# A change to a kernel

A Trainium2 kernel in raw Bass. Each change is traced through the code before it is run; then its result is given, and at the end why.

## The inputs

From the reference program:

~~~python
kernel_name = 'mk_seq_preln_d1_jaxref_r8_1cd66c'
~~~

The reference program's inputs, by name, type and shape:

~~~text
L0_attn_x: float32 [16, 256, 128]
L0_attn_Wq: float32 [8, 128, 128]
L0_attn_bq: float32 [8, 128]
L0_attn_Wk: float32 [8, 128, 128]
L0_attn_bk: float32 [8, 128]
L0_attn_Wv: float32 [8, 128, 128]
L0_attn_bv: float32 [8, 128]
L0_attn_Wo: float32 [8, 128, 128]
L0_attn_bo: float32 [8, 128]
L0_attn_g1: float32 [8, 128]
L0_attn_be1: float32 [8, 128]
L0_attn_g2: float32 [8, 128]
L0_attn_be2: float32 [8, 128]
L0_attn_W1: float32 [8, 128, 512]
L0_attn_c1: float32 [8, 512]
L0_attn_W2: float32 [8, 512, 128]
L0_attn_c2: float32 [8, 128]
L0_attn_gf: float32 [128]
L0_attn_bef: float32 [128]
L0_ffn_gamma: float32 [128]
L0_ffn_beta: float32 [128]
L0_ffn_router_w: float32 [8, 128]
L0_ffn_W1: float32 [8, 128, 512]
L0_ffn_W2: float32 [8, 512, 128]
~~~

## The kernel

This version passes the check below. Parts that the changes do not touch are left out, as marked.

~~~python
from contextlib import ExitStack
import numpy as np
import concourse.bass as bass
from concourse import mybir
F32 = mybir.dt.float32
F32R = mybir.dt.float32r
ALU = mybir.AluOpType
ACT = mybir.ActivationFunctionType
AX = mybir.AxisListType
P = 128
LAYERS = 8
EXPERTS = 8
HEADS, HEAD = 16, 8
FF = 4
HALVES = 8
T = 4
N = T * P
SLOTS = HALVES // 2
# ... lines 19 to 33 left out
PAIR_TOKENS = 2 * N
GROUP_OF = {p: g for g, ps_ in enumerate(GROUPS) for p in ps_}
REGION = [PAIR_TOKENS * len(ps_) for ps_ in GROUPS]
BLOCKS = [2 * PAIR_TOKENS * len(ps_) // P + EXPERTS - 1 for ps_ in GROUPS]
GROUP_ROWS = [EXPERTS * REGION[g] + (EXPERTS - 1) * P for g in range(len(GROUPS))]
GROUP_BASE = [sum(GROUP_ROWS[:g]) for g in range(len(GROUPS))]
XROWS = sum(GROUP_ROWS)
# ... lines 41 to 47 stand in the diff
ENTRIES, LEAD = 4, 3
PAIR_BLOCKS = 2 * PAIR_TOKENS // P
# ... lines 50 to 52 left out
FIRST = [sum(STAGE[:p]) for p in range(PAIRS)]
N_BLOCKS = sum(STAGE)
SECOND_GROUP = FIRST[GROUPS[1][0]]
EARLY = 2 * len(GROUPS[0])
STAGE_OF = [p for p in range(PAIRS) for _ in range(STAGE[p])]
# ... lines 58 to 61 left out
R_G1, R_B1, R_C2 = 3, 4, 5
R_BK = 6
# ... lines 64 to 73 stand in the diff
SWAP = (LAYERS - 1) * SLOTS - 1
ORDER[SWAP], ORDER[SWAP + 1] = ORDER[SWAP + 1], ORDER[SWAP]
def layer_at(l, s):
    return ORDER[l * SLOTS + s][0]
def half_at(l, s, h):
    return 2 * ORDER[l * SLOTS + s][1] + h
def begins_layer(l, s):
    return [k for k, _ in ORDER].index(layer_at(l, s)) == l * SLOTS + s
def final(l, s):
    return layer_at(l, s) == LAYERS - 1
def resid_upto(l, s, h):
    l, p = ORDER[l * SLOTS + s]
    return HALVES + (2 * ORDER.index((l - 1, p)) + h + 1 if l else 2 * p + h + 1 - HALVES)
def flips_upto(i, h):
    return HALVES + 2 * sum(k < LAYERS - 1 for k, _ in ORDER[:i]) + h + 1
def flipped_upto(l, s, h):
    return flips_upto(l * SLOTS + s, h)
# ... lines 91 to 101 stand in the diff
        def sb(name, shape, dt=F32):
            return ctx.enter_context(nc.sbuf_tensor(name, shape, dt))
        def sem(name):
            return ctx.enter_context(nc.semaphore(name))
# ... lines 106 to 109 left out
        def ps(b):
            return bank[b // 2][:, b % 2, :]
        x_all = sb("x_all", [P, HALVES, T, P])
        res_a = sb("res_a", [P, HALVES, T, P])
        xt_hi = sb("xt_hi", [P, HALVES, N], F32R)
        xt_lo = sb("xt_lo", [P, HALVES, N], F32R)
# ... lines 116 to 154 left out
        s2 = [sb(f"s2{h}", [P, T, P]) for h in two]
# ... lines 156 to 179 left out
        n_std = [sb(f"n_std{p}", [P, 2 * T]) for p in range(PAIRS)]
        n_shift = [sb(f"n_shift{p}", [P, 2 * T]) for p in range(PAIRS)]
# ... lines 182 to 188 stand in the diff
        ex = sb("ex", [P, 2 * T, EXPERTS + 1])
        rest = sb("rest", [P, 2 * T, EXPERTS])
# ... lines 191 to 223 left out
        pad = sb("pad", [P, 1, XW])
        xblk = [sb(f"xblk{k}", [P, XW]) for k in range(RING)]
        y_row = sb("y_row", [P, YB], I32)
        xs = nc.dram_tensor("xs", (XROWS, XW), F32, kind="Internal").ap()
        ys = nc.dram_tensor("ys", (2 * TOKENS, P), F32, kind="Internal").ap()
        def w1_slot(k):
            if k < 2 or k == 7:
                return third_w1 if k == 7 else (raw_w1, scaled_w1)[k]
# ... lines 232 to 237 stand in the diff
            if k < 2 * T:
                return kt[k // T][:, k % T, :]
# ... lines 240 to 242 left out
        def loaded(u, k):
            return (xt_hi, xt_lo)[k][:, u].bitcast(F32).rearrange("p (t n) -> p t n", t=T)
        x_in = [sem(f"x_in{u}") for u in range(HALVES)]
        col_in, row_in, router_in = sem("col_in"), sem("row_in"), sem("router_in")
# ... lines 247 to 254 stand in the diff
        gain_done, gain1_done = sem("gain_done"), sem("gain1_done")
        boff_done, bias_mm, bias_done = sem("boff_done"), sem("bias_mm"), sem("bias_done")
        q_mm, kvp_mm, kvm_mm, att_mm, attt_mm = (sem(n) for n in ("q_mm", "kvp_mm", "kvm_mm", "att_mm", "attt_mm"))
# ... lines 258 to 263 stand in the diff
        s1_done, stat1_done, mv1_done, x1_done, x1_lo_done = (sem(n) for n in ("s1_done", "stat1_done", "mv1_done", "x1_done", "x1_lo_done"))
        s2_done, stat2_done, mv2_done, x2_done, xt_lo_done = (sem(n) for n in ("s2_done", "stat2_done", "mv2_done", "x2_done", "xt_lo_done"))
        var1_done, pow1_done, rstd1_done = sem("var1_done"), sem("pow1_done"), sem("rstd1_done")
        var2_done, pow2_done, rstd2_done = sem("var2_done"), sem("pow2_done"), sem("rstd2_done")
        resf_mul, resf_done, resa_mul, resa_done = (sem(n) for n in ("resf_mul", "resf_done", "resa_mul", "resa_done"))
# ... lines 269 to 272 left out
        ft_mm, xnt_done = sem("ft_mm"), sem("xnt_done")
# ... lines 274 to 277 left out
        filled, w2_all_in = sem("filled"), sem("w2_all_in")
# ... lines 279 to 283 left out
        y_in = [sem(f"y_in{k}") for k in range(1 + HALVES - EARLY)]
# ... lines 285 to 287 left out
        LAST = LAYERS - 1
        def times(k, ring, n):
            return (n - k + ring - 1) // ring if n > k else 0
        def flip_bank(u):
            return 4 + u % 2 if u < 4 else (0, 3)[u % 2]
# ... lines 293 to 295 left out
        block = ctx.enter_context(nc.Block())
        @block.sync
# ... lines 298 to 331 stand in the diff
            sp.dma_start(col[:, :], cols).then_inc(col_in, 16)
            load_raw(0)
            sp.dma_start(x_all[:, 1], x[1]).then_inc(x_in[1], 16)
            load_rows(0, 0)
            for u in range(2, HALVES):
                sp.dma_start(x_all[:, u], x[u]).then_inc(x_in[u], 16)
# ... lines 338 to 348 stand in the diff
            def load_end_rows():
                for kind, to, summed in ((R_GIN, end_gin, LAST), (R_BIN, end_bin, LAST), (R_G1, end_g1, LAYERS)):
# ... lines 351 to 366 stand in the diff
            sp.dma_start(w2_all[:, :, :, :], w2[LAYERS:LAYERS + EXPERTS].rearrange("e (c p) n -> p e c n", p=P)
                         ).then_inc(w2_all_in, 16)
            experts, starts = {}, {}
            def load_entries(b):
# ... lines 371 to 375 left out
                for table_of, values, most_of in ((expert_of, experts, EXPERTS - 1), (start_of, starts, XROWS - P)):
                    _, got = nc.values_load_multi_w_load_instructions(
                        table_of[p][0:1, at:at + n], [mybir.EngineType.SP], min_val=0, max_val=most_of)
                    values.update(zip(range(b, b + n), got))
            def load_weights(b):
                if (b - FIRST[STAGE_OF[b]]) % ENTRIES == 0:
                    load_entries(b)
                if b == 0:
                    wait(sp, w1_split, LAYERS * 8)
                    wait(sp, bias_mm, LAYERS * 8)
                elif 2 <= b < 6:
                    sp.wait_ge(outer_done, b - 1)
                elif b == 6:
                    sp.wait_ge(resf_done, upto(LAST, 3, 0))
                    sp.wait_ge(t1_mm, upto(LAST, 3, 0))
                elif b == 7:
                    sp.wait_ge(w2_mm, upto(LAST, 3, 1))
# ... lines 393 to 396 left out
            def load_block(b):
# ... lines 398 to 406 left out
                sp.dma_start(xblk[b % RING][:, :], xs[bass.ds(starts.pop(b), P), :]).then_inc(block_in[b % RING], 16)
                if at + LEAD < STAGE[p]:
                    load_weights(b + LEAD)
            def load_results(u):
# ... lines 411 to 414 left out
                if u == 0:
                    sp.wait_ge(kvp_mm, upto(LAST, 3, 1))
# ... lines 417 to 433 left out
            sp.wait_ge(out_done, 16 * HALVES)
        @block.gpsimd
        def _(pool):
# ... lines 437 to 461 left out
            g.memset(pad[:, :, :], 0.0).then_inc(const_step, 1)
# ... lines 463 to 466 left out
            g.memset(var[0][:, :], 0.0).then_inc(const_done, 1)
            def router_constants():
# ... lines 469 to 485 left out
                g.iota(token_row[:, :, :], pattern=[[TOKENS, 2], [P, HALVES * T]], base=0, channel_multiplier=1
                       ).then_inc(const_step, 1)
# ... lines 488 to 536 stand in the diff
            def inv_std2(l, s, h):
                inv_std(2 + h, mv2_done, var2_done, pow2_done, rstd2_done, upto(l, s, h, base=8),
                        x2_done, upto(l, s - 1, h, base=8))
            def rows_of(kind, ring):
                return row[:, ring:ring + 1, kind, :].to_broadcast([P, T, P])
            def sum_rows(l, ring):
                wait(pool, row_in, l * 16 + 16)
                for kind, other in ((R_BIN, R_BO), (R_B1, R_C2)):
                    r = row[:, ring, kind, :]
# ... lines 546 to 555 stand in the diff
                offset_resid(l, s, h)
            def scale_resid(l, s, h):
                u = half_at(l, s, h)
# ... lines 559 to 571 stand in the diff
                g.tensor_scalar(r_sc[:, :], r_raw[:, :], col[:, C_GAMMA:C_GAMMA + 1], 0.0, ALU.mult, ALU.add).then_inc(r_prep, 1)
                wait(pool, bias_mm, LAYERS * 8)
                wait(pool, boff_done, LAYERS * 8)
# ... lines 575 to 577 left out
            def start_resid(u):
                pool.wait_ge(x2_done, u + 1)
# ... lines 580 to 592 left out
            wait(pool, rows_summed, 8)
            for u in range(HALVES // 2):
                start_resid(u)
            def offset_input(u):
                if u == 0:
                    pool.wait_ge(bef_in, 16)
                pool.wait_ge(x2_done, u + 1)
# ... lines 600 to 616 left out
            def slot(l, ring, s, first, last):
                p1, p2 = not first or s >= 1, not first or s >= 2
# ... lines 619 to 650 left out
                    resid_a(l, s - 2, 1)
                if first and s == 0:
# ... lines 653 to 659 stand in the diff
                    for u in range(4 * s - 8, 4 * s - 4):
                        offset_input(u)
            def scatter(p, i):
# ... lines 663 to 669 stand in the diff
                g.indirect_dma_start(
                    out=xs, out_offset=bass.IndirectOffsetOnAxis(ap=slot_i[p][:, k, at:at + 1], axis=0),
                    in_=xrow[u % XROW][:, k, t, :], in_offset=None).then_inc(sent[u % XROW], 16)
            def send_block(b):
                pool.wait_ge(y_done, b + 1)
                g.indirect_dma_start(
                    out=ys, out_offset=bass.IndirectOffsetOnAxis(ap=y_row[:, b % YB:b % YB + 1], axis=0),
# ... lines 677 to 699 left out
        def _(act):
            a = nc.scalar
            def load_table(func, column, loaded, count):
                wait(act, loaded, count)
                a.activation(warm[:, column:column + 1], ones[:, 0:1], func).then_inc(loaded, 1)
            def phi_q(l, s, h):
                of = layer_at(l, s)
# ... lines 707 to 713 stand in the diff
            def phi_k(l, s, h):
# ... lines 715 to 719 left out
            def split_x1(l, s, h):
                wait(act, t1_mm, upto(l, s, h))
                wait(act, w1_mm, upto(l, s - 1, h, per=FF))
                a.activation(x1_hi[h][:, :], ps(7 if h == 0 else 0), ACT.Copy).then_inc(x1_hi_done, 1)
            def gelu(l, s, h):
                lw = layer_at(l, s)
                if l == 0:
                    wait(act, resa_done, HALVES)
# ... lines 728 to 734 stand in the diff
                wait(act, attt_mm, upto(l, s, h))
# ... lines 736 to 744 stand in the diff
                                       scale=rstd[i][:, t:t + 1])
                ins.then_inc(tile_sem, 1)
# ... lines 747 to 753 stand in the diff
            def norm2(l, s, h):
                wait(act, rstd2_done, upto(l, s, h, base=8))
                scale_rows(2 + h, s2[h], s2[h], x2_done)
            def last_norm2(s, h):
                act.wait_ge(rstd2_done, upto(LAST, s, h, base=8))
# ... lines 759 to 762 left out
                ins.then_inc(x2_done, 1)
# ... lines 764 to 766 left out
            def start_split(u):
                wait(act, t2_mm, u + 1)
                a.activation(xt_hi[:, u], ps(START_BANK[u]), ACT.Copy).then_inc(xt_hi_done, 1)
            act.wait_ge(raw_in, 32)
            a.activation(this_qkv[:, 0, :], raw_qkv[:, :], ACT.Copy).then_inc(qkv_split, 4)
# ... lines 772 to 777 left out
            def slot(l, s, first, last):
                p1, p2 = not first or s >= 1, not first or s >= 2
# ... lines 780 to 802 left out
                if p2:
# ... lines 804 to 807 left out
                copy_att(l, s, 1)
# ... lines 809 to 815 stand in the diff
                    norm2(l, s - 2, 1)
                load_table(ACT.Exp, 1, exp_table, l * SLOTS + s)
                if flips:
                    split_xt(l, s - 2, 1)
                if first and s == 0:
# ... lines 821 to 831 left out
            def token_copy(u):
                act.wait_ge(xn_done, (u + 1) * T)
                a.activation(xrow[u % XROW][:, 1, :, 0:P], xrow[u % XROW][:, 0, :, 0:P], ACT.Copy).then_inc(xrow_done, 1)
# ... lines 835 to 847 left out
            def silu(b):
                act.wait_ge(up_mm, b + 1)
                wait(act, down_mm, b - 1)
                a.activation(hid[b % 2][:, 0, :], ps(4 + b % 2), ACT.Silu).then_inc(up_done, 1)
# ... lines 852 to 856 left out
            act.wait_ge(const_done, 1)
# ... lines 858 to 878 left out
            for b in range(N_BLOCKS):
# ... lines 880 to 908 left out
                elif b in range(61, 61 + 2 * HALVES, 2):
                    keep_sum((b - 61) // 2)
        @block.vector
        def _(dve):
            d = nc.vector
            stats = [0]
            def moments(i, src, stats, mvs, count):
# ... lines 916 to 922 stand in the diff
            def keys_values(l, s, h):
                ring = layer_at(l, s) % 2
                wait(dve, kvp_mm, upto(l, s, h))
                wait(dve, kvm_mm, upto(l, s - 1, h))
                for half in two:
                    b = (1, 4)[h] + half
                    src = ps(b).rearrange("p (t n) -> p t n", t=2)
# ... lines 930 to 937 left out
                ins.then_inc(v_done, 1)
            def queries(l, s, h):
                wait(dve, q_exp, upto(l, s, h))
                wait(dve, att_mm, upto(l, s - 1, h))
                d.scalar_tensor_tensor(out=qt[h][:, :], in0=ps(3 * h), scalar=bq_one[:, bass.ds(layer_at(l, s), 1)],
                                       in1=eq[h][:, :], op0=ALU.add, op1=ALU.max).then_inc(qt_done, 1)
# ... lines 944 to 947 left out
            def mask_kv(l, s, h):
# ... lines 949 to 953 left out
                d.tensor_tensor(kv[h][:, :, P:KVW], src[:, :, P:P + 1].to_broadcast([P, 2, HEADS]),
                                mask[:, P:KVW].unsqueeze(1).to_broadcast([P, 2, HEADS]), ALU.mult).then_inc(kv_done, 1)
# ... lines 956 to 970 left out
            def add_res1(l, s, h):
                u = half_at(l, s, h)
                wait(dve, wo_mm, upto(l, s, h))
                wait(dve, resa_done, resid_upto(l, s, h))
                wait(dve, t1_mm, upto(l, s - 1, h))
                wait(dve, resf_mul, upto(l, s - 1, h))
                d.tensor_tensor(s1[h][:, :, :], ps(7 - h).rearrange("p (t n) -> p t n", t=T), res_a[:, u],
                                ALU.add).then_inc(s1_done, 1)
            def moments1(l, s, h):
                wait(dve, s1_done, upto(l, s, h))
                wait(dve, rstd1_done, upto(l, s - 1, h))
                moments(h, s1[h], stat1_done, mv1_done, upto(l, s, h))
            def lo_x1(l, s, h):
                wait(dve, x1_hi_done, upto(l, s, h))
                wait(dve, w1_mm, upto(l, s - 1, h, per=FF))
                d.tensor_tensor(x1_lo[h][:, :], ps(7 if h == 0 else 0), x1_hi[h][:, :].bitcast(F32),
                                ALU.subtract).then_inc(x1_lo_done, 1)
# ... lines 988 to 995 stand in the diff
                    wait(dve, resa_mul, upto(l, s - 1, h))
                d.tensor_tensor(s2[h][:, :, :], ps(down_bank(l, s, h)).rearrange("p (t n) -> p t n", t=T),
                                res_f[h][:, :, :], ALU.add).then_inc(s2_done, 1)
            def moments2(l, s, h):
                wait(dve, s2_done, upto(l, s, h))
                wait(dve, rstd2_done, upto(l, s - 1, h, base=8))
                moments(2 + h, s2[h], stat2_done, mv2_done, upto(l, s, h, base=8))
            def low_part(u, b):
                d.tensor_tensor(xt_lo[:, u], ps(b), xt_hi[:, u].bitcast(F32), ALU.subtract).then_inc(xt_lo_done, 1)
# ... lines 1005 to 1010 stand in the diff
                b = ps(1)
                kvb = row[:, ring, R_BK:R_BK + 2, :]
                bq = col[:, bass.ds(l + C_BQ, 1)]
                c1 = col[:, bass.ds(l * FF + C_C1, FF)]
                d.tensor_tensor(kvb, b[:, 0:2 * P].rearrange("p (a b) -> p a b", a=2), kvb, ALU.add)
                d.scalar_tensor_tensor(out=bq_neg[:, bass.ds(l, 1)], in0=b[:, 256:257], scalar=-1.0, in1=bq,
                                       op0=ALU.mult, op1=ALU.subtract)
                d.scalar_tensor_tensor(out=bq_one[:, bass.ds(l, 1)], in0=b[:, 256:257], scalar=1.0, in1=bq,
                                       op0=ALU.add, op1=ALU.add)
                d.tensor_tensor(c1, b[:, 260:260 + FF], c1, ALU.add).then_inc(bias_done, 8)
# ... lines 1021 to 1023 left out
            def start_lo(u):
                wait(dve, xt_hi_done, u + 1)
# ... lines 1026 to 1028 left out
            dve.wait_ge(qkv_split, 4)
            d.tensor_tensor(this_qkv[:, 1, :], raw_qkv[:, :], this_qkv[:, 0, :].bitcast(F32),
                            ALU.subtract).then_inc(qkv_split, 4)
# ... lines 1032 to 1044 left out
            def half_moments(k, u, src, mvs):
# ... lines 1046 to 1051 left out
                ins.then_inc(mvs, 1)
            def stack_moments(u):
                if u < T:
                    wait(dve, resa_done, HALVES + 2 * ORDER.index((LAST, u // 2)) + u % 2 + 1)
# ... lines 1056 to 1063 left out
            def last_inv(s):
                dve.wait_ge(mv2_done, upto(LAST, s, 1, base=8))
# ... lines 1066 to 1102 left out
            def sum_moments(u):
                dve.wait_ge(outer_done, u + 1)
# ... lines 1105 to 1111 stand in the diff
                if p1:
                    moments1(l, s - 1, 1)
# ... lines 1114 to 1156 left out
                if p2:
# ... lines 1158 to 1160 left out
                if s == 2 and last:
                    dve.wait_ge(rb_mm, 1)
                    d.tensor_copy(r_bias[:, :, :], ps(1)[:, 0:2 * EXPERTS].rearrange("p (k e) -> p k e", k=2)
# ... lines 1164 to 1169 stand in the diff
                    add_res2(l, s - 1, 0)
                add_res1(l, s, 0)
                add_res1(l, s, 1)
                moments1(l, s, 0)
                if first and s == 0:
                    start_lo(6)
                    start_lo(7)
                if last and s == 2:
# ... lines 1178 to 1183 stand in the diff
                dve.wait_ge(x2_done, upto(LAST, u // 2, u % 2, base=8))
                link(d.tensor_tensor(res_a[:, u], s2[u % 2][:, :, :], end_gin.to_broadcast([P, T, P]), ALU.mult))
                d.tensor_tensor(res_a[:, u], res_a[:, u], end_bin.to_broadcast([P, T, P]), ALU.add).then_inc(z_done, 1)
                dve.wait_ge(z_done, u - T + 1)
            def over_experts(x):
                return x.unsqueeze(2).to_broadcast([P, 2 * T, EXPERTS])
# ... lines 1190 to 1213 left out
            def first_choice(p):
                if p == 0:
                    dve.wait_ge(const_done, 2)
# ... lines 1217 to 1230 left out
            def slots(p):
# ... lines 1232 to 1243 left out
                count = ps(1)[0:1, 4 * T * EXPERTS:4 * T * EXPERTS + EXPERTS]
# ... lines 1245 to 1392 left out
        def _(pe):
# ... lines 1394 to 1429 left out
            def attention(l, s, h, first):
# ... lines 1431 to 1434 left out
                else:
                    wait(pe, hid_done, upto(l, s - 1, 0, per=FF) - 3)
# ... lines 1437 to 1444 left out
            def flips(u):
                pe.wait_ge(outer_done, u + 1)
                if u < 2:
                    pe.wait_ge(v_done, upto(LAST, 3, 1))
                elif u < 4:
                    pe.wait_ge(hid_done, upto(LAST, 3, 1, per=FF))
                elif u < 6:
                    pe.wait_ge(s2_done, upto(LAST, 3, 1))
                if u >= 2:
                    pe.wait_ge(xnt_done, u - 1)
                flip(flip_bank(u), x_all[:, u]).then_inc(ft_mm, 1)
# ... lines 1456 to 1458 left out
            def out_proj(l, s, h):
# ... lines 1460 to 1464 left out
                wait(pe, hid_done, upto(l, s - 1, 1, per=FF) - h)
# ... lines 1466 to 1468 left out
                ins.then_inc(wo_mm, 1)
            def flip_x1(l, s, h, tail=False):
                wait(pe, x1_done, upto(l, s, h))
                if h == 1 and not tail:
                    wait(pe, qt_done, upto(l, s + 1, 0))
                flip(7 if h == 0 else 0, s1[h]).then_inc(t1_mm, 1)
            def ff_up(l, s, h, between=None):
                of = layer_at(l, s)
                up = next_w1 if of == LAST else this_w1
                if begins_layer(l, s) and h == 0:
                    if of == LAST:
                        pe.wait_ge(w1_split, LAYERS * 8)
                    else:
                        wait(pe, w1_in, of * 16 + 16)
                wait(pe, x1_lo_done, upto(l, s, h))
                for c in range(FF):
                    chunk = slice(c * P, (c + 1) * P)
                    if h == 0 and c == 3:
                        wait(pe, s2_done, upto(l, s - 1, 1))
                    if h == 1 and c < 3:
                        wait(pe, hid_done, upto(l, s, 0, per=FF) - 2 + c)
                    if l == LAST and s == 2 and h == 0 and 1 <= c < 3:
                        pe.wait_ge(xnt_done, c)
                    three(ps(3 + h + c), up[:, 0, chunk], up[:, 1, chunk], x1_hi[h][:, :], x1_lo[h][:, :]
                          ).then_inc(w1_mm, 1)
                    if c == 1 and between is not None:
                        between()
            def ff_down(l, s, h, between=None):
# ... lines 1497 to 1500 left out
                wait(pe, hid_done, upto(l, s, h, per=FF))
                if h == 1:
                    wait(pe, s1_done, upto(l, s, 1) if l == LAST and s == 3 else upto(l, s + 1, 1))
# ... lines 1504 to 1509 left out
                ins.then_inc(w2_mm, 1)
            def flip_x2(l, s, h):
                wait(pe, x2_done, upto(l, s, h, base=8))
                wait(pe, hid_done, upto(l, s + 1, 1, per=FF) - 3 + h)
                flip(4 + h, s2[h]).then_inc(t2_mm, 1)
            def bias_products(l):
                if isinstance(l, int) and l == 0:
                    pe.wait_ge(col_in, 16)
                wait(pe, raw_in, l * 32 + 32)
                wait(pe, boff_done, l * 8 + 8)
# ... lines 1520 to 1525 left out
                ins.then_inc(bias_mm, 8)
            def router_bias():
                pe.wait_ge(r_prep, 2)
                t_.matmul(ps(1)[:, 0:EXPERTS], boff[:, :], r_raw[:, :], start=True, stop=True)
                t_.matmul(ps(1)[:, EXPERTS:2 * EXPERTS], ones[:, :], r_sc[:, :], start=True, stop=True).then_inc(rb_mm, 1)
            pe.wait_ge(const_done, 1)
            def start(u):
                pe.wait_ge(x2_done, u + 1)
                if 4 <= u < 6:
                    pe.wait_ge(xt_lo_done, u - 1)
                elif u >= 6:
                    pe.wait_ge(v_done, 2)
                flip(START_BANK[u], first_norm(u)).then_inc(t2_mm, 1)
            start(0)
            start(1)
# ... lines 1541 to 1547 stand in the diff
                    start(2)
                    start(3)
                if p2:
# ... lines 1551 to 1579 left out
                if first and s == 0:
                    pe.wait_ge(xt_lo_done, 6)
# ... lines 1582 to 1588 left out
            def router_product(p):
                pe.wait_ge(xnt_done, 2 * p + 2)
# ... lines 1591 to 1597 left out
            def rank(p):
                pe.wait_ge(member_done, p + 1)
                if p == 0:
                    pe.wait_ge(const_done, 2)
# ... lines 1602 to 1616 left out
            def flip_block(b):
# ... lines 1618 to 1621 left out
                t_.transpose(ps(2)[:, 0:P], xblk[b % RING][:, 0:P], ident[:, :]).then_inc(xf_mm, 1)
            def block_up(b):
                pe.wait_ge(x_t_done, b + 1)
                if b < 2:
                    pe.wait_ge(hid_done, upto(LAST, 3, 1, per=FF))
# ... lines 1627 to 1709 left out
~~~

## The check

Each version is built for the chip and then run in the instruction-level simulator with its race detector on. The run must end, and the outputs must be finite and agree with the reference within bounds. A version can fail by a data race, a semaphore race, a deadlock, NaN or inf, wrong values, a read of memory that it has not written, or a refusal by the build. The simulator fills memory that was never written with NaN and refuses most reads of bytes that still belong to an earlier tile.

## Change 1, to the kernel above

~~~diff
--- before.py
+++ after.py
@@ -41,7 +41,8 @@
 XW = P + 2
 TOKENS = HALVES * N
 FILLS = LAYERS - 2
-FILL = XROWS // P // FILLS
+PIECES = 3
+FILL = XROWS // P // FILLS // PIECES
 RING, YB, XROW = 8, 22, 4
 THIRD, THIRDS = 10, 16
 FOURTH, FOURTHS = 29, 16
@@ -64,10 +65,6 @@
 def wait(eng, sem, count):
     if not isinstance(count, int) or count > 0:
         eng.wait_ge(sem, count)
-def wait_apart(eng, sem, count, passed):
-    wait(eng, sem, count)
-    if not isinstance(count, int):
-        eng.sem_inc(passed, 1)
 def upto(l, s, h, per=1, base=0):
     return l * (HALVES * per) + per * (2 * s + h + 1 + base)
 ORDER = [(l, p) for l in range(LAYERS) for p in range(SLOTS)]
@@ -91,11 +88,26 @@
 def input_upto(l, s, h):
     l, p = ORDER[l * SLOTS + s]
     return flips_upto(ORDER.index((l - 1, p)), h) if l else 2 * p + h + 1
+def next_use(i):
+    k, p = ORDER[i]
+    return ORDER.index((k + 1, p))
+MOVED = [k < LAYERS - 1 and next_use(i) >= i + SLOTS for i, (k, _) in enumerate(ORDER)]
+FLIPPED = [k < LAYERS - 1 and not MOVED[i] for i, (k, _) in enumerate(ORDER)]
+BLOCK = 32
+QUADRANTS = P // BLOCK
+def swapped(l, s):
+    return l * SLOTS + s >= 0 and MOVED[l * SLOTS + s]
+def flipped(l, s):
+    return l * SLOTS + s >= 0 and FLIPPED[l * SLOTS + s]
+def moves_upto(l, s, h=1):
+    return 2 * sum(MOVED[:l * SLOTS + s]) + h + 1
+def pe_flips_upto(l, s, h):
+    return HALVES + 2 * sum(FLIPPED[:l * SLOTS + s]) + h + 1
 def banks_upto(l, s):
     i = l * SLOTS + s
-    while ORDER[i][0] == LAYERS - 1:
+    while i >= 0 and not FLIPPED[i]:
         i -= 1
-    return flips_upto(i, 1)
+    return flips_upto(i, 1) if i >= 0 else HALVES
 def build(nc, x, rows, cols, wqkv, wo, w1, w2, router, out):
     ctx = ExitStack()
     with ctx:
@@ -182,7 +194,8 @@
         half8 = sb("half8", [P, 2 * T])
         newton = sb("newton", [P, 2 * T])
         xrow = [sb(f"xrow{k}", [P, 2, T, XW]) for k in range(XROW)]
-        xn_t = [sb(f"xn_t{k}", [P, N]) for k in range(2)]
+        feature = sb("feature", [P, 2, N])
+        xn_t = [feature[:, k, :] for k in range(2)]
         raw = sb("raw", [P, 2 * T, EXPERTS])
         offset = [sb(f"offset{k}", [P, 2 * T, EXPERTS]) for k in two]
         rel = sb("rel", [P, 2 * T, EXPERTS + 1])
@@ -232,6 +245,8 @@
             return (res_a[:, k - 2] if k < 6 else s1[0][:, :, :]).rearrange("p t n -> p (t n)")
         last_w2 = third_w1[:, :].rearrange("p (c n) -> p c n", c=FF)
         end_gin, end_bin, end_g1 = row[:, 0:1, R_BO, :], row[:, 0:1, R_C2, :], row[:, 1:2, R_BO, :]
+        def turned(h):
+            return xrow[0][:, h, :, 0:P]
         def x_t(k):
             return eq[k][:, 0:P]
         def y_slot(k):
@@ -247,8 +262,6 @@
         raw_in, last_in = sem("raw_in"), sem("last_in")
         qkv_in, wo_in, w1_in, w2_in = sem("qkv_in"), sem("wo_in"), sem("w1_in"), sem("w2_in")
         out_done = sem("out_done")
-        pool_passed, act_passed, dve_passed, sp_passed = (
-            sem(n) for n in ("pool_passed", "act_passed", "dve_passed", "sp_passed"))
         const_step, const_done, rows_summed = sem("const_step"), sem("const_done"), sem("rows_summed")
         qkv_scaled, qkv_split = sem("qkv_scaled"), sem("qkv_split")
         w1_scaled, w1_split = sem("w1_scaled"), sem("w1_split")
@@ -258,6 +271,7 @@
         wo_mm, t1_mm, w1_mm, w2_mm, t2_mm = (sem(n) for n in ("wo_mm", "t1_mm", "w1_mm", "w2_mm", "t2_mm"))
         q_rel, q_exp, k_rel, k_exp, attt_sb = (sem(n) for n in ("q_rel", "q_exp", "k_rel", "k_exp", "attt_sb"))
         exp_table, gelu_table = sem("exp_table"), sem("gelu_table")
+        turned_done, swapped_in = sem("turned_done"), sem("swapped_in")
         x1_hi_done, hid_done, xt_hi_done = sem("x1_hi_done"), sem("hid_done"), sem("xt_hi_done")
         kt_done, v_done, qt_done, k_done, kv_done = (sem(n) for n in ("kt_done", "v_done", "qt_done", "k_done", "kv_done"))
         den_done, rec_done, att_done = sem("den_done"), sem("rec_done"), sem("att_done")
@@ -298,34 +312,34 @@
         def _(sp):
             def load_raw(l):
                 if not isinstance(l, int) or l > 0:
-                    wait_apart(sp, qkv_split, l * 8, sp_passed)
-                    wait_apart(sp, w1_scaled, l * 8, sp_passed)
-                    wait_apart(sp, bias_mm, l * 8, sp_passed)
+                    wait(sp, qkv_split, l * 8)
+                    wait(sp, w1_scaled, l * 8)
+                    wait(sp, bias_mm, l * 8)
                 sp.dma_start(raw_qkv[:, :], wqkv[bass.ds(l, 1)].rearrange("l p n -> (l p) n")).then_inc(raw_in, 16)
                 sp.dma_start(raw_w1[:, :], w1[bass.ds(l, 1)].rearrange("l p n -> (l p) n")).then_inc(raw_in, 16)
             def set_qkv(l):
-                wait_apart(sp, qkv_split, l * 8 + 8, sp_passed)
-                wait_apart(sp, kvp_mm, upto(l, -1, 1), sp_passed)
+                wait(sp, qkv_split, l * 8 + 8)
+                wait(sp, kvp_mm, upto(l, -1, 1))
                 sp.dma_start(this_qkv[:, :, :].bitcast(F32), next_qkv[:, :, :].bitcast(F32)).then_inc(qkv_in, 16)
             def set_wo(l):
                 if l < LAST:
-                    wait_apart(sp, wo_mm, upto(l, -1, 1), sp_passed)
+                    wait(sp, wo_mm, upto(l, -1, 1))
                 sp.dma_start((this_wo if l < LAST else last_wo)[:, :], wo[bass.ds(l, 1)].rearrange("l p n -> (l p) n")
                              ).then_inc(wo_in if l < LAST else last_in, 16)
             def set_w1(l):
-                wait_apart(sp, w1_split, l * 8 + 8, sp_passed)
-                wait_apart(sp, w1_mm, upto(l, -1, 1, per=FF), sp_passed)
+                wait(sp, w1_split, l * 8 + 8)
+                wait(sp, w1_mm, upto(l, -1, 1, per=FF))
                 sp.dma_start(this_w1[:, :, :].bitcast(F32), next_w1[:, :, :].bitcast(F32)).then_inc(w1_in, 16)
             def set_w2(l):
                 if l < LAST:
-                    wait_apart(sp, w2_mm, upto(l, -1, 1), sp_passed)
+                    wait(sp, w2_mm, upto(l, -1, 1))
                 sp.dma_start(this_w2[:, :, :] if l < LAST else last_w2,
                              w2[bass.ds(l, 1)].rearrange("l (c p) n -> (l p) c n", p=P)
                              ).then_inc(w2_in if l < LAST else last_in, 16)
             def load_rows(l, ring):
                 if not isinstance(l, int) or l > 1:
-                    wait_apart(sp, resf_done, l * 8 - 8, sp_passed)
-                    wait_apart(sp, v_done, l * 8 - 8, sp_passed)
+                    wait(sp, resf_done, l * 8 - 8)
+                    wait(sp, v_done, l * 8 - 8)
                 sp.dma_start(row[:, ring:ring + 1].rearrange("p l r n -> p (l r n)"),
                              rows[bass.ds(l, 1)].rearrange("l n -> (l n)").partition_broadcast(P)).then_inc(row_in, 16)
             sp.dma_start(x_all[:, 0], x[0]).then_inc(x_in[0], 16)
@@ -338,11 +352,39 @@
             sp.dma_start(r_raw[:, :], router).then_inc(router_in, 16)
             sp.dma_start(bef[:, :], rows[LAYERS, R_B1 * P:(R_B1 + 1) * P].partition_broadcast(P)).then_inc(bef_in, 16)
             set_wo(0)
+            def swap_blocks(l, s):
+                if not swapped(l, s):
+                    return
+                sp.wait_ge(turned_done, moves_upto(l, s))
+                if any(MOVED[:l * SLOTS + s]):
+                    sp.wait_ge(xt_lo_done, flipped_upto(l, s, 0) - 1)
+                both = xrow[0][:, :, :, :].rearrange("p h t c -> p (h t) c")
+                for q in range(QUADRANTS):
+                    for f in range(QUADRANTS):
+                        sp.dma_start(
+                            feature[f * BLOCK:(f + 1) * BLOCK].rearrange("p h (t n) -> p (h t) n", n=P)
+                            [:, :, q * BLOCK:(q + 1) * BLOCK],
+                            both[q * BLOCK:(q + 1) * BLOCK, :, f * BLOCK:(f + 1) * BLOCK]).then_inc(swapped_in, 16)
+            def fill(first):
+                if first == 0:
+                    sp.wait_ge(const_done, 1)
+                sp.dma_start(xs.rearrange("(n p) c -> p n c", p=P)[:, bass.ds(first, FILL)],
+                             pad[:, :, :].to_broadcast([P, FILL, XW])).then_inc(filled, 16)
             def layer(l, ring):
+                swap_blocks(l, -3)
                 load_raw(l + 1)
                 set_w1(l)
+                if l > 0:
+                    fill((l - 1) * PIECES * FILL)
+                swap_blocks(l, -2)
                 load_rows(l + 1, 1 - ring)
                 set_w2(l)
+                if l > 0:
+                    fill(((l - 1) * PIECES + 1) * FILL)
+                swap_blocks(l, -1)
+                if l > 0:
+                    fill(((l - 1) * PIECES + 2) * FILL)
+                swap_blocks(l, 0)
                 if l + 1 < LAST:
                     set_qkv(l + 1)
                 set_wo(l + 1)
@@ -351,16 +393,12 @@
                     wait(sp, rows_summed, summed * 8)
                     sp.dma_start(to, rows[LAYERS:LAYERS + 1, kind * P:(kind + 1) * P].rearrange("l n -> (l n)")
                                  .partition_broadcast(P).unsqueeze(1)).then_inc(last_in, 16)
-            def fill(first):
-                if isinstance(first, int) and first == 0:
-                    sp.wait_ge(const_done, 1)
-                sp.dma_start(xs.rearrange("(n p) c -> p n c", p=P)[:, bass.ds(first, FILL)],
-                             pad[:, :, :].to_broadcast([P, FILL, XW])).then_inc(filled, 16)
             layer(0, 0)
             sp.wait_ge(const_done, 1)
             for l in range(1, LAST):
                 layer(l, l % 2)
-                fill((l - 1) * FILL)
+            swap_blocks(LAST, -3)
+            swap_blocks(LAST, -2)
             set_w2(LAST)
             load_end_rows()
             sp.wait_ge(wo_mm, upto(LAST, 3, 1))
@@ -488,49 +526,49 @@
                 pool.wait_ge(const_step, 17)
                 g.memset(slot_f[:, :, :], 0.0).then_inc(const_done, 1)
             def scale_qkv(l):
-                wait_apart(pool, raw_in, l * 32 + 32, pool_passed)
+                wait(pool, raw_in, l * 32 + 32)
                 if not isinstance(l, int) or l > 1:
-                    wait_apart(pool, qkv_split, l * 8, pool_passed)
-                wait_apart(pool, boff_done, l * 8, pool_passed)
+                    wait(pool, qkv_split, l * 8)
+                wait(pool, boff_done, l * 8)
                 g.tensor_copy(gain[:, 0:1], col[:, bass.ds(l + C_GIN, 1)]).then_inc(gain_done, 4)
                 g.tensor_copy(gain[:, 1:2], col[:, bass.ds(l + C_BIN, 1)]).then_inc(gain_done, 4)
-                wait_apart(pool, gain_done, l * 8 + 8, pool_passed)
+                wait(pool, gain_done, l * 8 + 8)
                 if not isinstance(l, int) or l > 0:
                     g.tensor_scalar(scaled_qkv[:, :], raw_qkv[:, :], gain[:, 0:1], 0.0,
                                     ALU.mult, ALU.add).then_inc(qkv_scaled, 8)
-                wait_apart(pool, bias_mm, l * 8, pool_passed)
+                wait(pool, bias_mm, l * 8)
                 g.tensor_scalar(boff[:, :], ones[:, :], gain[:, 1:2], 0.0,
                                 ALU.mult, ALU.add).then_inc(boff_done, 8)
             def split_qkv(l):
-                wait_apart(pool, qkv_scaled, l * 8, pool_passed)
-                wait_apart(pool, qkv_in, l * 16 - 16, pool_passed)
+                wait(pool, qkv_scaled, l * 8)
+                wait(pool, qkv_in, l * 16 - 16)
                 g.tensor_scalar(next_qkv[:, 0, :], scaled_qkv[:, :], 1.0, 0.0, ALU.mult, ALU.add).then_inc(qkv_split, 4)
-                wait_apart(pool, qkv_split, l * 8 + 4, pool_passed)
+                wait(pool, qkv_split, l * 8 + 4)
                 g.tensor_tensor(next_qkv[:, 1, :], scaled_qkv[:, :], next_qkv[:, 0, :].bitcast(F32),
                                 ALU.subtract).then_inc(qkv_split, 4)
             def scale_w1(l):
-                wait_apart(pool, raw_in, l * 32 + 32, pool_passed)
-                wait_apart(pool, w1_split, l * 8, pool_passed)
+                wait(pool, raw_in, l * 32 + 32)
+                wait(pool, w1_split, l * 8)
                 g.tensor_copy(gain1[:, :], col[:, bass.ds(l + C_G1, 1)]).then_inc(gain1_done, 8)
-                wait_apart(pool, gain1_done, l * 8 + 8, pool_passed)
+                wait(pool, gain1_done, l * 8 + 8)
                 g.tensor_scalar(scaled_w1[:, :], raw_w1[:, :], gain1[:, :], 0.0,
                                 ALU.mult, ALU.add).then_inc(w1_scaled, 8)
             def hi_w1(l):
-                wait_apart(pool, w1_scaled, l * 8 + 8, pool_passed)
-                wait_apart(pool, w1_in, l * 16, pool_passed)
+                wait(pool, w1_scaled, l * 8 + 8)
+                wait(pool, w1_in, l * 16)
                 g.tensor_scalar(next_w1[:, 0, :], scaled_w1[:, :], 1.0, 0.0, ALU.mult, ALU.add).then_inc(w1_split, 4)
             def lo_w1(l):
-                wait_apart(pool, w1_split, l * 8 + 4, pool_passed)
+                wait(pool, w1_split, l * 8 + 4)
                 g.tensor_tensor(next_w1[:, 1, :], scaled_w1[:, :], next_w1[:, 0, :].bitcast(F32),
                                 ALU.subtract).then_inc(w1_split, 4)
             def inv_std(i, mvs, var_sem, pow_sem, rstd_sem, count, used=None, previous=0):
-                wait_apart(pool, used, previous, pool_passed)
-                wait_apart(pool, mvs, count, pool_passed)
+                wait(pool, used, previous)
+                wait(pool, mvs, count)
                 g.tensor_scalar(shift[i][:, :], mv[i][:, :, 0], -1.0, 0.0, ALU.mult, ALU.add)
                 g.tensor_scalar(var[i][:, :], mv[i][:, :, 1], 1.0, EPS, ALU.mult, ALU.add).then_inc(var_sem, 1)
-                wait_apart(pool, var_sem, count, pool_passed)
+                wait(pool, var_sem, count)
                 g.tensor_tensor(rstd[i][:, :], var[i][:, :], neg_half[:, :], ALU.pow).then_inc(pow_sem, 1)
-                wait_apart(pool, pow_sem, count, pool_passed)
+                wait(pool, pow_sem, count)
                 g.tensor_tensor(shift[i][:, :], shift[i][:, :], rstd[i][:, :], ALU.mult).then_inc(rstd_sem, 1)
             def inv_std1(l, s, h):
                 inv_std(h, mv1_done, var1_done, pow1_done, rstd1_done, upto(l, s, h), x1_done, upto(l, s - 1, h))
@@ -546,10 +584,10 @@
                     g.tensor_tensor(r, r, row[:, ring, other, :], ALU.add).then_inc(rows_summed, 4)
             def resid_f(l, s, h):
                 lw = layer_at(l, s) % 2
-                wait_apart(pool, x1_done, upto(l, s, h), pool_passed)
-                wait_apart(pool, s2_done, upto(l, s - 1, h), pool_passed)
+                wait(pool, x1_done, upto(l, s, h))
+                wait(pool, s2_done, upto(l, s - 1, h))
                 g.tensor_tensor(res_f[h][:, :, :], s1[h][:, :, :], rows_of(R_G1, lw), ALU.mult).then_inc(resf_mul, 1)
-                wait_apart(pool, resf_mul, upto(l, s, h), pool_passed)
+                wait(pool, resf_mul, upto(l, s, h))
                 g.tensor_tensor(res_f[h][:, :, :], res_f[h][:, :, :], rows_of(R_B1, lw), ALU.add).then_inc(resf_done, 1)
             def resid_a(l, s, h):
                 scale_resid(l, s, h)
@@ -559,13 +597,13 @@
                 if final(l, s):
                     pool.wait_ge(last_in, 80)
                 r = end_gin.to_broadcast([P, T, P]) if final(l, s) else rows_of(R_GIN, (layer_at(l, s) + 1) % 2)
-                wait_apart(pool, x2_done, upto(l, s, h, base=8), pool_passed)
-                wait_apart(pool, s1_done, upto(l, s, h), pool_passed)
+                wait(pool, x2_done, upto(l, s, h, base=8))
+                wait(pool, s1_done, upto(l, s, h))
                 g.tensor_tensor(res_a[:, u], s2[h][:, :, :], r, ALU.mult).then_inc(resa_mul, 1)
             def offset_resid(l, s, h):
                 u = half_at(l, s, h)
                 r = end_bin.to_broadcast([P, T, P]) if final(l, s) else rows_of(R_BIN, (layer_at(l, s) + 1) % 2)
-                wait_apart(pool, resa_mul, upto(l, s, h), pool_passed)
+                wait(pool, resa_mul, upto(l, s, h))
                 g.tensor_tensor(res_a[:, u], res_a[:, u], r, ALU.add).then_inc(resa_done, 1)
             def prep_router():
                 pool.wait_ge(router_in, 16)
@@ -653,7 +691,7 @@
                     router_constants()
                 if s == 1 and not last:
                     sum_rows(l + 1, 1 - ring)
-                    wait_apart(pool, rows_summed, l * 8 + 16, pool_passed)
+                    wait(pool, rows_summed, l * 8 + 16)
                 elif (s == 2 and l + 1 == LAST) or (s == 3 and l + 1 < LAST):
                     hi_w1(l + 1)
                 if first and s >= 2:
@@ -663,7 +701,7 @@
                 u, k, t = 2 * p + i // (2 * T), i // T % 2, i % T
                 if t == 0:
                     if u == 0 and k == 0:
-                        pool.wait_ge(filled, 16 * FILLS)
+                        pool.wait_ge(filled, 16 * FILLS * PIECES)
                     pool.wait_ge(slot_done, p + 1)
                     pool.wait_ge(xrow_done, u + 1)
                 at = (u % 2) * T + t
@@ -707,7 +745,7 @@
                 if begins_layer(l, s) and h == 0:
                     wait(act, bias_done, of * 8 + 8)
                 wait(act, q_mm, upto(l, s, h))
-                wait_apart(act, qt_done, upto(l, s - 1, h), act_passed)
+                wait(act, qt_done, upto(l, s - 1, h))
                 a.activation(eq[h][:, :], ps(3 * h), ACT.Relu, bias=bq_neg[:, bass.ds(of, 1)], scale=-1.0).then_inc(q_rel, 1)
                 wait(act, q_rel, upto(l, s, h))
                 a.activation(eq[h][:, :], eq[h][:, :], ACT.Exp, scale=-1.0).then_inc(q_exp, 1)
@@ -728,7 +766,7 @@
                 for c in range(FF):
                     if c == 0:
                         wait(act, w2_mm, upto(l, s - 1, h))
-                    wait_apart(act, w1_mm, upto(l, s, h, per=FF) - (FF - 1 - c), act_passed)
+                    wait(act, w1_mm, upto(l, s, h, per=FF) - (FF - 1 - c))
                     a.activation(hid[h][:, c, :], ps(3 + h + c), ACT.Gelu,
                                  bias=col[:, bass.ds(lw * FF + (C_C1 + c), 1)]).then_inc(hid_done, 1)
             def copy_att(l, s, h):
@@ -736,9 +774,13 @@
                 wait(act, wo_mm, upto(l, s - 1, h))
                 a.activation(att_t[h][:, :], ps(2 * h), ACT.Copy).then_inc(attt_sb, 1)
             def split_xt(l, s, h):
-                wait(act, t2_mm, flipped_upto(l, s, h))
+                wait(act, t2_mm, pe_flips_upto(l, s, h))
                 wait(act, kvp_mm, upto(l, s, h))
                 a.activation(xt_hi[:, half_at(l, s, h)], ps(4 + h), ACT.Copy).then_inc(xt_hi_done, 1)
+            def split_moved(l, s, h):
+                wait(act, swapped_in, 16 * QUADRANTS * QUADRANTS * (moves_upto(l, s) // 2))
+                wait(act, kvp_mm, upto(l, s, h))
+                a.activation(xt_hi[:, half_at(l, s, h)], feature[:, h, :], ACT.Copy).then_inc(xt_hi_done, 1)
             def scale_rows(i, src, dst, tile_sem):
                 for t in range(T):
                     ins = a.activation(dst[:, t, :], src[:, t, :], ACT.Identity, bias=shift[i][:, t:t + 1],
@@ -747,7 +789,7 @@
             def feature_rows(u):
                 act.wait_ge(ft_mm, u + 1)
                 wait(act, r_mm, u // 2)
-                a.activation(xn_t[u % 2][:, :], ps(flip_bank(u)), ACT.Copy).then_inc(xnt_done, 1)
+                a.activation(xn_t[u % 2], ps(flip_bank(u)), ACT.Copy).then_inc(xnt_done, 1)
             def norm1(l, s, h):
                 wait(act, rstd1_done, upto(l, s, h))
                 scale_rows(h, s1[h], s1[h], x1_done)
@@ -809,7 +851,10 @@
                 if last and s == 3:
                     norm2(l, s - 2, 1)
                     return
-                flips = p2 and not final(l, s - 2)
+                flips = p2 and flipped(l, s - 2)
+                if swapped(l, s - 3):
+                    split_moved(l, s - 3, 0)
+                    split_moved(l, s - 3, 1)
                 if flips:
                     split_xt(l, s - 2, 0)
                 if p2:
@@ -916,7 +961,7 @@
                 for t in range(T):
                     ins = d.bn_stats(stat[i][:, t, :], src[:, t, :])
                 ins.then_inc(stats, 1)
-                wait_apart(dve, stats, count, dve_passed)
+                wait(dve, stats, count)
                 for t in range(T):
                     ins = d.bn_aggr(mv[i][:, t, :], stat[i][:, t, :])
                 ins.then_inc(mvs, 1)
@@ -988,8 +1033,10 @@
             def add_res2(l, s, h):
                 wait(dve, w2_mm, upto(l, s, h))
                 wait(dve, resf_done, upto(l, s, h))
-                if l * SLOTS + s > 0 and not final(l, s - 1):
-                    wait(dve, t2_mm, flipped_upto(l, s - 1, h))
+                if flipped(l, s - 1):
+                    wait(dve, t2_mm, pe_flips_upto(l, s - 1, h))
+                elif swapped(l, s - 1):
+                    wait(dve, turned_done, moves_upto(l, s - 1, h))
                 if l == LAST and s == 3:
                     dve.wait_ge(z_done, h + 1)
                 else:
@@ -1005,6 +1052,15 @@
             def lo_xt(l, s, h):
                 wait(dve, xt_hi_done, flipped_upto(l, s, h))
                 low_part(half_at(l, s, h), 4 + h)
+            def lo_moved(l, s, h):
+                wait(dve, xt_hi_done, flipped_upto(l, s, h))
+                u = half_at(l, s, h)
+                d.tensor_tensor(xt_lo[:, u], feature[:, h, :], xt_hi[:, u].bitcast(F32),
+                                ALU.subtract).then_inc(xt_lo_done, 1)
+            def turn(l, s, h):
+                wait(dve, x2_done, upto(l, s, h, base=8))
+                wait(dve, swapped_in, 16 * QUADRANTS * QUADRANTS * (moves_upto(l, s) // 2 - 1))
+                d.transpose(turned(h), s2[h][:, :, :]).then_inc(turned_done, 1)
             def biases(l, ring):
                 wait(dve, bias_mm, l * 8 + 8)
                 wait(dve, row_in, l * 16 + 16)
@@ -1105,7 +1161,8 @@
                 half_moments(1, u, x_all, mvg_done)
             def slot(l, ring, s, first, last):
                 p1, p2 = not first or s >= 1, not first or s >= 2
-                flips = p2 and not final(l, s - 2)
+                flips = p2 and flipped(l, s - 2)
+                turns = p2 and swapped(l, s - 2)
                 if begins_layer(l, s):
                     wait(dve, bias_done, layer_at(l, s) * 8 + 8)
                 keys_values(l, s, 0)
@@ -1164,6 +1221,11 @@
                                   ).then_inc(rb_done, 1)
                     stack_moments(0)
                     stack_moments(1)
+                if turns:
+                    turn(l, s - 2, 0)
+                if swapped(l, s - 3):
+                    lo_moved(l, s - 3, 0)
+                    lo_moved(l, s - 3, 1)
                 if flips:
                     lo_xt(l, s - 2, 0)
                 if p1:
@@ -1178,6 +1240,8 @@
                     outer_residual(0)
                 if flips:
                     lo_xt(l, s - 2, 1)
+                if turns:
+                    turn(l, s - 2, 1)
                 if last and s == 2:
                     outer_residual(1)
             def last_residual(u):
@@ -1541,7 +1605,7 @@
             bias_products(0)
             def slot(l, s, first, last):
                 p1, p2 = not first or s >= 1, not first or s >= 2
-                flips2 = p2 and not final(l, s - 2)
+                flips2 = p2 and flipped(l, s - 2)
                 project(l, s, 0, first, last)
                 project(l, s, 1, first, last)
                 if first and s == 0:
~~~

### Trace

**Step 1. Hunks in order.**
- Constants: `PIECES = 3`, smaller `FILL`; `wait_apart` goes.
- Helpers: `next_use`, `MOVED`, `FLIPPED`, `moves_upto`, `pe_flips_upto`, a new `banks_upto`.
- `feature` [128, 2, 512] replaces the two `xn_t` tiles; `turned(h)` is a view of `xrow[0]`.
- Semaphores: the four `*_passed` go; `turned_done` and `swapped_in` come.
- SP: plain waits; `swap_blocks` (16 DMAs each); `fill` moved into `layer`; two `swap_blocks` calls before `set_w2(LAST)`.
- Pool: plain waits; `filled` target `16 * FILLS * PIECES`.
- ACT: `split_xt` on `pe_flips_upto`; `split_moved`; `feature_rows` indexing.
- DVE: `add_res2` wait, `lo_moved`, `turn`, and their places in `slot`.
- PE: `flips2` uses `flipped`.

**Step 2. Which entries move?** `SWAP` = 7·4−1 = 27, so `ORDER[27]` = (7,0) and `ORDER[28]` = (6,3). Ordinary entries have `next_use(i)` = i+4, hence moved. Entry 24 = (6,0) is next used at 27, which is i+3: flipped. Entry 28 = (6,3) is next used at 31: flipped. Entry 23 = (5,3) is next used at 28: moved. So `MOVED` holds for 0..23, 25 and 26; entries 27 and 29..31 are final. SP calls cover 4l−3 to 4l for l = 0..6, then 25 and 26. Each moved entry is swapped once, in ascending order.

**Step 3. Is the transpose right?** A page of the Trainium skill on VectorE says its transpose works in 32×32 blocks only. After `d.transpose`, turned[32q+j, 32f+i] = s2[32q+i, 32f+j]. The DMA sends block (q, f) to feature partitions 32f.. and columns 32q.., so feature[32f+j, 32q+i] = s2[32q+i, 32f+j]. That is the full transpose, per half and per tile t. Both sides merge (h t) evenly: strides 512 and 128 in `feature`, 520 and 130 in `xrow[0]`. Partitions stay in dim 0. The arithmetic is sound.

**Step 4. Does `fill` still cover `xs`?** The group list is left out; `GROUPS[1][0]` needs at least two groups. With two groups covering four pairs, `XROWS` = 8·4096 + 2·896 = 34560, which is 270 blocks. `FILL` = 270//6//3 = 15. The first call starts at 0, a middle one (l = 3) at 90, the last (l = 6, third piece) at 255, ending at 270. 18 calls give 288 = 16·6·3, the count `scatter` waits for.

**Step 5. Are `xrow[0]` and `feature` safe against reuse?** `turn` for entry i waits `swapped_in` ≥ 256·(`moves_upto`//2 − 1), meaning every earlier swap has landed; the first gives 0, the third 512. `swap_blocks` waits `xt_lo_done` ≥ `flipped_upto(l, s, 0) - 1`; for entry 2 that is 8+4 = 12, so both `lo_moved` of entry 1 are finished. Those in turn wait `xt_hi_done`, so ACT has read `feature` too. Buffer reuse closes. The 16 DMAs share one semaphore, yet only the full multiple of 256 is awaited, and the next batch cannot start before `split_moved` passed that total.

**Step 6. Do the xt counts keep their order?** ACT at slot i does `split_moved(i-3)` and then `split_xt(i-2)`. At slot 26 that is 23 then 24; slot 28 gives 25; slot 29 gives 26; slot 30 gives 28. The order is ascending, so `flipped_upto` remains a valid target.

**Step 7. Can SP block on a turn while holding back a load that the turn needs? Early layers.** SP layer 0 reaches `swap_blocks(0, 0)` and waits `turned_done` ≥ 2, from DVE slot 2. Next comes `set_qkv(1)`, waiting `kvp_mm` ≥ 8, from slot 3; its data is needed in slot 4. In SP layer 1, `swap_blocks(1, -2)` (entry 2) precedes `set_w2(1)`. `turn(2, 1)` is at the end of DVE slot 4, after `add_res2(l, s - 1, 0)` for entry 3. Entry 3 is layer 0 and uses the layer 0 weights already in `this_w2`. Layer 1's w2 is first needed for entry 4, in slot 5. No cycle at the first trips. For l = 3, entry 10 precedes `set_w2(3)`: its turn is in slot 12, with w2 needed for entry 12 in slot 13. Same slack of one slot.

**Step 8. The same question at the end.** After layer 6, SP runs

`swap_blocks(LAST, -3)`, `swap_blocks(LAST, -2)`, `set_w2(LAST)`, `load_end_rows()`.

The first is entry 25, turned in slot 27. The second is entry 26: `sp.wait_ge(turned_done, moves_upto(l, s))`. `sum(MOVED[:26])` = 24 + 1 = 25, so the target is 2·25 + 1 + 1 = 52, reached only with `turn` of entry 26, h = 1.

Entry 26 is turned in DVE slot 28, which is `slot(7, …, s=0)`. The printed order there: `turn(l, s - 2, 0)` (value 51), `lo_moved` of entry 25, then under `p1` `add_res2(l, s - 1, 0)`, then `add_res1`, `moments1`, and only after those `turn(l, s - 2, 1)`.

`add_res2(7, -1, 0)` waits `w2_mm` ≥ `upto(7, -1, 0)` = 56 − 2 + 0 + 1 = 55. Entries 0..26 supply 54, so the 55th is `ff_down` of entry 27, h = 0.

**Step 9. Which weights does that `ff_down` need?** Because of the swap, entry 27 is (7,0), a layer 7 half, one position earlier than in Step 7's pattern. Layer 7's second-layer weights go to `last_w2`, and the only line that loads them is `set_w2(LAST)`, signalling `last_in`. `this_w2` cannot serve: it holds layer 6, still wanted by entry 28 = (6,3). So PE must hold for that load. The body of `ff_down` holding this wait is left out, but any correct order of the printed DMA before that read requires one.

The circle: SP waits for `turned_done` 52; DVE reaches that increment only past `w2_mm` ≥ 55; PE makes 55 only after `last_w2` has been loaded; SP issues that load only after its wait. In the code before the change, `set_w2(LAST)` followed `layer(6)` with no wait on a turn, so the circle is new.

**Step 10. Could another path free it?** `set_wo(LAST)` is issued earlier, inside `layer(6)`, and gives only 16 of `last_in`. Only `turn` increments `turned_done`; the vector queue is in order, so `turn(…, 1)` cannot overtake `add_res2`. SP's queue likewise holds `set_w2(LAST)` behind its `wait_ge`. Nothing breaks the circle, and it does not depend on timing.

**Step 11. Remaining places.** `xn_t[k]` becomes an access pattern and `feature_rows` drops its second index accordingly. `scatter` and `token_copy` reuse `xrow[0]` only in the later routing phase; their fillers are partly left out. `add_res2` waits `turned_done` before rewriting `s2[h]`, and `x2_done` orders `turn` after `norm2`. Left-out uses of `wait_apart`, if any, cannot be judged.

**Step 12. Weighing.** The transpose, buffer reuse and fill counts hold. The certain fault is the end-of-loop circle of SP, DVE and PE at slot 28, met on every schedule. The forecast is a hang; the remaining doubt is the unseen wait in `ff_down`.

Verdict before the run: it deadlocks (chance of passing: 6 in 100).

### Result

The version deadlocked.

~~~text
DeadlockException: Deadlock detected!
simulate(): machine quiescent with 9 timeline(s) still parked — deadlock:
  Core 0: DVE waits for PE, PE waits for SP, SP waits for DVE.
  Core 0: DVE is stuck at I-12634 (EventSemaphore, just before kernel.py:1022): wo_mm (Sem135) is 54 and must be >= 55. PE I-18906 (Matmult, kernel.py:1531) would add 1, but comes 4 instructions after I-18902, where PE is stuck; 9 more instructions would add to it.
  Core 0: PE is stuck at I-18902 (EventSemaphore, just before kernel.py:1531): last_in (Sem112) is 16 and must be >= 80. SP I-672 (DMACopy, kernel.py:336) would add 16, but comes 34 instructions after I-637, where SP is stuck; 3 more instructions would add to it.
  Core 0: SP is stuck at I-637 (EventSemaphore, just before kernel.py:364): turned_done (Sem147) is 49 and must be >= 50. DVE I-12655 (StreamTranspose, kernel.py:1063) would add 1, but comes 16 instructions after I-12634, where DVE is stuck; 2 more instructions would add to it.
  Core 0: ACT is stuck at I-8133 (EventSemaphore, just before kernel.py:749): q_mm (Sem130) is 56 and must be >= 57. PE I-18916 (Matmult, kernel.py:1462) would add 1, but comes 12 instructions after I-18902, where PE is stuck; 7 more instructions would add to it.
  Core 0: PL is stuck at I-5110 (TensorScalarPtr, kernel.py:567): mv1_done (Sem162) is 54 and must be >= 55. DVE I-1
~~~

## Trying a fix

Steps 8 and 9 have the right circle but meet it one entry late. SP needs `turned_done` 50, which is `moves_upto(LAST, -3)` = 2·24 + 2, so it stands in `swap_blocks(LAST, -3)`, entry 25. In slot 27 `turn(l, s - 2, 1)` follows `add_res1(l, s, 0)`, and that needs `wo_mm` ≥ `upto(6, 3, 0)` = 55. PE, before that product of entry 27 = (7,0), needs `last_in` 80: 16 for `set_wo(LAST)`, 16 for `set_w2(LAST)`, 48 for `load_end_rows()`. Only the first has come, and the other 64 stand behind SP's swap. The two swap calls placed before the loads set this off. Both must follow all four loads; moving only entry 26's swap would leave this circle. The ACT wait is a consequence; the Pool part is cut.

~~~diff
--- before.py
+++ after.py
@@ -398,8 +398,8 @@
             for l in range(1, LAST):
                 layer(l, l % 2)
+            set_w2(LAST)
+            load_end_rows()
             swap_blocks(LAST, -3)
             swap_blocks(LAST, -2)
-            set_w2(LAST)
-            load_end_rows()
             sp.wait_ge(wo_mm, upto(LAST, 3, 1))
             sp.dma_start(w2_all[:, :, :, :], w2[LAYERS:LAYERS + EXPERTS].rearrange("e (c p) n -> p e c n", p=P)
~~~

`set_w2(LAST)` has no wait, and `load_end_rows()` waits at most for `rows_summed` 64, which Pool reaches in slot 25. So `last_in` reaches 80 without a turn of entry 25 or 26. Their swaps then follow slots 27 and 28, and are first read in slots 28 and 29. No count or space changes. The doubt is a fault in the last slots or the routing phase, which the hang hid, where `feature` and `xrow[0]` are reused. Chance of passing: 84 in 100.

The patched version passed the check.

The run confirms that the late loads need no turn and that no later fault was hidden; a chip run is still owed. It cures the circle by order in SP's queue alone, adding no wait or count. It keeps every swap and gives up only issuing the swaps of entries 25 and 26 ahead of the loads. The other swaps stay in `layer`, and no printed place needs the same mend.

## Why change 1 failed

The rule comes from the code and the message: a load that another engine needs before it can make a count must not queue behind the wait for that count. Before the change SP's queue held no wait on a turn, so no load could stand behind one. The Trainium skill's page on debugging hangs lists an unsatisfiable set of semaphore waits as a cause, so a chip would hang too (not run).

The trace in hindsight. The forecast was right, but the circle was placed one slot late. Step 8 put the loads behind the swaps, yet passed over entry 25 with "turned in slot 27". Step 9's "SP waits for `turned_done` 52; DVE reaches that increment only past `w2_mm` ≥ 55" fits the code for entry 26 but is not the circle that was met. Step 12's "at slot 28" should be slot 27, and its doubt, "the unseen wait in `ff_down`", concerned the wrong product: the wait for `last_in`, in lines left out, already held PE before the `wo_mm` matmul. Step 10's 16 of `last_in` is confirmed. Step 9 inferred a left-out wait and put it in `ff_down`; the message shows PE held at a wait for `last_in` before the `wo_mm` product. Step 4 assumed two groups. The entry 26 circle was not met in a run of its own; the order in the patched version removes it too.

To carry over. When a wait is added to a queue that also issues loads, take each such wait in queue order, list every wait the awaited engine meets before its increment, and check that none needs a load issued later on that queue, above all where the layer order is swapped.
